# A change to a kernel

A Trainium2 kernel in raw Bass. Each change is traced through the code before it is run; then its result is given, and at the end why.

## The inputs

From the reference program:

~~~python
kernel_name = 'mk_decoder_postln_d1_seqx_r8_9449c5'
~~~

The reference program's inputs, by name, type and shape:

~~~text
x: float32 [32, 64, 128]
ctx_1024: float32 [32, 64, 128]
mask_BxS2_bf1: bool [32, 64]
L0_attn_beta: float32 [16]
L0_attn_Wq: float32 [128, 128]
L0_attn_bq: float32 [128]
L0_attn_Wk: float32 [128, 128]
L0_attn_bk: float32 [128]
L0_attn_Wv: float32 [128, 128]
L0_attn_bv: float32 [128]
L0_attn_Wo: float32 [128, 128]
L0_attn_bo: float32 [128]
L0_xattn_W_q: float32 [128, 128]
L0_xattn_W_kv: float32 [128, 256]
L0_xattn_W_c: float32 [128, 128]
L0_ffn_w_gate: float32 [128, 8]
L0_ffn_c_fc: float32 [8, 128, 384]
L0_ffn_c_proj: float32 [8, 192, 128]
~~~

## The kernel

This version passes the check below. Parts that the changes do not touch are left out, as marked.

~~~python
from contextlib import ExitStack
import numpy as np
import concourse.bass as bass
from concourse import mybir
ALU = mybir.AluOpType
ACT = mybir.ActivationFunctionType
AX = mybir.AxisListType
F32 = mybir.dt.float32
BF16 = mybir.dt.bfloat16
U32 = mybir.dt.uint32
U8 = mybir.dt.uint8
S, B, C = 32, 64, 128
N = S * B
H, D = 16, 8
T = 128
NT = N // T
CT = 4
CH = CT * T
NC = N // CH
G = 4
I = H // G
V9 = D + 1
HV = H * V9
# ... lines 24 to 27 left out
UW = UT * T
E, K2, CAP = 8, 2, 512
F = 192
FR = F - 128
ROW = C + 2
EPS = 1e-5
SP_SLOTS, POOL_SLOTS = range(0, 4), range(4, J)
YS = 6
# ... lines 36 to 46 stand in the diff
    k = np.zeros((128, K_COLS), np.float32)
    k[:, K_ID:K_ID + 128] = np.eye(128)
    k[:, K_TRI:K_TRI + 128] = np.triu(np.ones((128, 128)), 1)
    s = np.arange(S)
    k[:, K_CAUSAL:K_CAUSAL + S] = (s[None, :] >= (np.arange(128) % S)[:, None])
    w = (1.0 / np.float32(10000.0) ** (np.arange(1, D + 1, 2, dtype=np.float32) / np.float32(D))).astype(np.float32)
    d = HEAD_MAJOR % D
    angle = np.arange(1, B + 1, dtype=np.float32)[None, :] * w[d // 2][:, None]
    sign = np.where(d % 2 == 0, -1.0, 1.0)[:, None]
    scale = 1.0 / np.sqrt(np.float64(D))
    k[:, K_COSQ:K_COSQ + B] = np.cos(angle) * scale
    k[:, K_SINQ:K_SINQ + B] = np.sin(angle) * sign * scale
    k[:, K_COSK:K_COSK + B] = np.cos(angle)
    k[:, K_SINK:K_SINK + B] = np.sin(angle) * sign
    k[:, K_RANK:K_RANK + E] = E - np.arange(E)
    k[0, K_BASE:K_BASE + E] = CAP * np.arange(E)
    k[:, K_LIM:K_LIM + E] = CAP * (np.arange(E) + 1)
    rest = np.float64(-1e9)
    for r in range(3):
        bits = np.array([rest], np.float32).view(np.uint32) & np.uint32(0xFFFF0000)
        part = bits.view(np.float32)[0]
        for p in (r, 64 + r):
            k[p, K_COEF:K_COEF + 3] = (1.0, part, -part)
# ... lines 70 to 78 stand in the diff
def decoder_layer(nc, xT_d, ctxT_d, mask_d, maskT_d, cols_d, w1_d, w2_d, wg_d, fc_d, proj_d, const_d, dest_d, blank_d, out):
    with ExitStack() as ctx:
        def sb(name, shape, dt=F32):
            return ctx.enter_context(nc.sbuf_tensor(name, shape, dt))
        def sem(name):
            return ctx.enter_context(nc.semaphore(name))
        slots_d = nc.dram_tensor("slots_d", (E * CAP, ROW), F32, kind="Internal").ap()
        picks_d = nc.dram_tensor("picks_d", (K2 * N, C), F32, kind="Internal").ap()
        xT = sb("xT", [128, N])
        ctxT = sb("ctxT", [128, N])
        x1T = sb("x1T", [128, N])
# ... lines 90 to 93 left out
        pj0 = sb("pj0", [128, E, C])
        pj1 = sb("pj1", [128, E, C])
        cst = sb("cst", [128, K_COLS])
# ... lines 97 to 99 left out
        dest = sb("dest", [128, NT, K2], U32)
        blank = sb("blank", [128, ROW])
        tri = sb("tri", [128, 128], BF16)
        ones = sb("ones", [128, 128], BF16)
        nrow = sb("nrow", [128, N], BF16)
        mcol8 = sb("mcol8", [128, NT], U8)
        mcol = sb("mcol", [128, NT])
        wide = sb("wide", [128, 2, J, CH])
        VB = sb("VB", [128, 2, 2 * CT, G, HV])
        vn = sb("vn", [128, 2, CT, H, V9])
        soft = sb("soft", [128, 4, CH])
        work = sb("work", [128, 4, CH])
        ra = sb("ra", [128, 2, CH])
        rb = sb("rb", [128, 2, CH])
        qT2 = sb("qT2", [128, 2, CH])
        early = sb("early", [128, max(N + 2 * UT * CH, NT * K2 * ROW)])
        x1n = sb("x1n", [128, 2, UT, C])
        x2T = sb("x2T", [128, CH])
# ... lines 118 to 121 left out
        mv = sb("mv", [128, 3 * NT, 2])
        lnv = sb("lnv", [128, 3 * NT])
        r0 = sb("r0", [128, 3 * NT])
        r1 = sb("r1", [128, 3 * NT])
# ... lines 126 to 128 left out
        mx2 = sb("mx2", [128, 2, H])
        mparts = sb("mparts", [128, 2, 2 * H], BF16)
        mT = sb("mT", [128, 2, 2 * H], BF16)
        negE = sb("negE", [128, H], BF16)
        fcs = fc[:, :, :].rearrange("p e f -> p (e f)")
        pjs = pj0[:, :, :].rearrange("p e f -> p (e f)")
        SETS = [[soft[:, n, :] for n in range(4)],
                [fcs[:, n * CH:(n + 1) * CH] for n in range(4)],
                [fcs[:, 4 * CH:5 * CH], fcs[:, 5 * CH:6 * CH], pjs[:, 0:CH], pjs[:, CH:2 * CH]],
                [ra[:, 0, :], ra[:, 1, :], rb[:, 0, :], rb[:, 1, :]],
                [x1T[:, n * CH:(n + 1) * CH] for n in range(4)]]
        xlin, ebuf, lbuf, wbuf = ([SETS[n % 5][k] for n in range(2 * NC)] for k in range(4))
        qs, ks = ([work[:, 2 * n + i, :] for i in range(2)] for n in range(2))
        xb = early[:, 0:N]
        P1 = [early[:, N + i * UT * CH:N + (i + 1) * UT * CH].rearrange("p (r i j s) -> p r i j s", r=R2, i=UT, j=J) for i in range(2)]
        xrow = early[:, 0:NT * K2 * ROW].rearrange("p (t k n) -> p t k n", t=NT, k=K2)
        kT2 = [pj[:, :, :].rearrange("p e f -> p (e f)")[:, i * CH:(i + 1) * CH] for pj in (pj1, pj0) for i in range(2)]
# ... lines 146 to 149 left out
        et = [wflat[:, e * CT * ROW:(e + 1) * CT * ROW].rearrange("p (j n) -> p j n", j=CT) for e in range(E)]
        YB = E * CT * ROW
        ys = [wflat[:, YB + e * CT * C:YB + (e + 1) * CT * C].rearrange("p (j n) -> p j n", j=CT) for e in range(YS)]
        xeT = [ra[:, 0, :], ra[:, 1, :]]
        sil = [soft[:, 2 * i:2 * i + 2, :] for i in range(2)]
        hid = [work[:, 2 * i:2 * i + 2, :] for i in range(2)]
        vflat = VB[:, :, :, :, :].rearrange("p a x g v -> p (a x g v)")
        Y = [vflat[:, k * NT * C:(k + 1) * NT * C].rearrange("p (t c) -> p t c", c=C) for k in range(2)]
        Z = vflat[:, 2 * NT * C:3 * NT * C].rearrange("p (t c) -> p t c", c=C)
        R = vflat[:, 3 * NT * C:4 * NT * C].rearrange("p (t c) -> p t c", c=C)
# ... lines 160 to 165 left out
        pick = sb("pick", [128, K2, CT, E])
        mem = sb("mem", [128, CT, E], BF16)
        taken = sb("taken", [128, NG, E], BF16)
        base = sb("base", [128, E], BF16)
        pos = sb("pos", [128, CT, E])
        pp = sb("pp", [128, K2, CT, E])
        over = sb("over", [128, CT, E])
        slot = sb("slot", [128, NT, K2], U32)
        PA = ctx.enter_context(nc.psum_tensor("PA", [128, 2, 512], F32))
        PB = ctx.enter_context(nc.psum_tensor("PB", [128, 2, 512], F32))
        P4, P5, P6, P7 = (ctx.enter_context(nc.psum_tensor(f"P{i}", [128, 512], F32))[:, :] for i in (4, 5, 6, 7))
        PS2 = [PA, PB]
        ld_x = [sem(f"ld_x{c}") for c in range(NC)]
# ... lines 179 to 185 stand in the diff
        pe_bias, bias_ready, sc_ready, xb_ready = sem("pe_bias"), sem("bias_ready"), sem("sc_ready"), sem("xb_ready")
        rows_ready, mcol_ready = sem("rows_ready"), sem("mcol_ready")
        act_chain, dve_chain, pool_chain = sem("act_chain"), sem("dve_chain"), sem("pool_chain")
        widened_pool = sem("widened_pool")
        widened = [sem(f"widened{i}") for i in range(2)]
        pe_qk, pe_v, pe_s1, pe_pv1, pe_out1, pe_t1 = (sem(n) for n in ("pe_qk", "pe_v", "pe_s1", "pe_pv1", "pe_out1", "pe_t1"))
        sp_abs, sp_lin, sp_exp, sp_ln, sp_w, sp_done = (sem(n) for n in ("sp_abs", "sp_lin", "sp_exp", "sp_ln", "sp_w", "sp_done"))
        v_copied = sem("v_copied")
        vb1_in = [sem(f"vb1_in{i}") for i in range(2)]
        vb2_in = [sem(f"vb2_in{i}") for i in range(2)]
        p1_ready, rden1, o_norm1, o_ready1 = sem("p1_ready"), sem("rden1"), sem("o_norm1"), sem("o_ready1")
        mv1, r01, shift1, norm1, x1T_ready = sem("mv1"), sem("r01"), sem("shift1"), sem("norm1"), sem("x1T_ready")
        pe_k, k_evac, k_done, pe_q, q_evac, q_done, pe_q0, q0_mul, q0_done = (
            sem(n) for n in ("pe_k", "k_evac", "k_done", "pe_q", "q_evac", "q_done", "pe_q0", "q0_mul", "q0_done"))
        pe_s2, max_ready, pe_sub, exp_done, pt_ready, pe_pv2 = (
            sem(n) for n in ("pe_s2", "max_ready", "pe_sub", "exp_done", "pt_ready", "pe_pv2"))
        rden2, o_norm2, o_ready2, pe_out2, mv2, r02, shift2, norm2 = (
            sem(n) for n in ("rden2", "o_norm2", "o_ready2", "pe_out2", "mv2", "r02", "shift2", "norm2"))
        pe_t2, x2T_ready, pe_gate, gate_sub, gate_exp, mem_ready, taken_ready, pe_cum, slot_ready = (
            sem(n) for n in ("pe_t2", "x2T_ready", "pe_gate", "gate_sub", "gate_exp", "mem_ready", "taken_ready", "pe_cum", "slot_ready"))
        scattered = sem("scattered")
        et_in = [sem(f"et_in{e}") for e in range(E)]
        pe_te, xeT_ready, pe_h, sil_ready, hid_ready, pe_y, ys_ready = (
            sem(n) for n in ("pe_te", "xeT_ready", "pe_h", "sil_ready", "hid_ready", "pe_y", "ys_ready"))
# ... lines 210 to 216 stand in the diff
        QK_BANK = [P4, P5, P6, PB[:, 0, :], P4, P5, P6, P7]
        def out1(u):
            return (P4, P5)[u % 2]
        def bank2(m):
            return P6 if m == NG - 2 else P4
        def gate_psum(m):
            n = GROUPS[m][1]
            return (P6 if m == NG - 1 else P5)[:, CT * E:(CT + n) * E].rearrange("p (t e) -> p t e", e=E)
        def cum_psum(m):
            return P5[:, 0:GROUPS[m][1] * E].rearrange("p (t e) -> p t e", e=E)
        def behind(k, off):
            return [m for m, (t0, n) in enumerate(GROUPS) if k == t0 + n - 1 + off]
        pv2 = P7[:, 0:I * G * V9]
        def due(k, off):
            return [(k - off) // CT] if k >= off and (k - off) % CT == 0 and (k - off) // CT < NC else []
        def table(key_col):
            return cst[:, None, key_col:key_col + B].to_broadcast([128, CH // B, B])
        def by_s(ap):
            return ap.rearrange("p (s b) -> p s b", b=B)
        def widened_count(w):
            return 16 * (J * (w // 2 + 1) - (len(POOL_SLOTS) if w % 2 == 0 else 0))
# ... lines 238 to 244 stand in the diff
                for k in range(K2):
# ... lines 246 to 251 stand in the diff
            return PA[:, 0, :], PA[:, 1, :], P6[:, :]
        block = ctx.enter_context(nc.Block())
        @block.sync
        def _(sp):
            w1_v = w1_d.rearrange("p (a n) -> p a n", a=4)
            sp.dma_start(w1[:, 0:2, :], w1_v[:, 0:2, :]).then_inc(ld_wqk, 16)
            sp.dma_start(xT[:, 0:CH], xT_d[:, 0:CH]).then_inc(ld_x[0], 16)
            sp.dma_start(w1[:, 2:4, :], w1_v[:, 2:4, :]).then_inc(ld_wvo, 16)
            for c in range(1, NC):
                sp.dma_start(xT[:, c * CH:(c + 1) * CH], xT_d[:, c * CH:(c + 1) * CH]).then_inc(ld_x[c], 16)
            def widen(w):
                src, b = (qs[w % 2] if w < NC else kT2[w - NC]), w % 2
                if w < NC:
                    sp.wait_ge(sp_done, 2 * w + 1)
                else:
                    sp.wait_ge(k_done, w - NC + 1)
                if w < 2:
                    sp.wait_ge(z_wide[w], 1)
                elif w < NC + 2:
                    sp.wait_ge(pe_s1, UPC * (w - 1))
                else:
                    sp.wait_ge(pe_s2, CT * (w - 1 - NC))
                for j in (SP_SLOTS if w == 0 else range(J)):
                    sp.dma_start(wide[j:128:8, b, j, :], src[j:128:8, :]).then_inc(widened[b], 16)
            def place1(c):
                sp.wait_ge(v_copied, c + 1)
                if c == 0:
                    sp.wait_ge(z_vb[0], 1)
                if c >= 2:
                    sp.wait_ge(pe_pv1, UPC * (c - 1))
                x = (c % 2) * CT
                for g in range(G):
                    sp.dma_start(VB[32 * g:32 * g + 32, 0, x:x + CT, g, :],
                                 vn[32 * g:32 * g + 32, c % 2, :, :, :].rearrange("p i h v -> p i (h v)")).then_inc(vb1_in[c % 2], 16)
            def place2(c):
                b = (c + 1) % 2
                sp.wait_ge(v_copied, NC + c + 1)
                if c == 0:
                    sp.wait_ge(z_vb[1], 1)
                elif c == 1:
                    sp.wait_ge(pe_pv1, NU)
                else:
                    sp.wait_ge(pe_pv2, CT * (c - 1))
                for g in range(G):
                    for k in range(2):
                        a = 32 * (2 * (g // 2) + k)
                        sp.dma_start(VB[32 * g:32 * g + 32, b, k:2 * CT:2, g, :],
# ... lines 299 to 305 left out
            place1(2)
            place1(3)
            widen(4)
            place2(0)
            widen(5)
            place2(1)
            widen(6)
# ... lines 313 to 336 stand in the diff
            def link(ins):
                chain[0] += 1
                ins.then_inc(pool_chain, 1)
                pool.wait_ge(pool_chain, chain[0])
            def softplus_rest(c, r):
                n = 2 * c + r
                pool.wait_ge(sp_exp, n + 1)
                link(pool.tensor_scalar(wbuf[n], ebuf[n], 1.0, 1.0, ALU.mult, ALU.add))
                link(pool.tensor_scalar(wbuf[n], wbuf[n], -1.0, 1.0, ALU.mult, ALU.add))
                pool.tensor_tensor(wbuf[n], ebuf[n], wbuf[n], ALU.add).then_inc(sp_w, 1)
            def rope_sum(s, cos, sin, dst):
                pool.tensor_tensor(by_s(ra[:, s, :]), by_s(ra[:, s, :]), table(cos), ALU.mult)
                link(pool.tensor_tensor(by_s(rb[:, s, :]), by_s(rb[:, s, :]), table(sin), ALU.mult))
                return pool.tensor_tensor(dst, ra[:, s, :], rb[:, s, :], ALU.add)
# ... lines 351 to 372 left out
            pool.tensor_scalar(nrow[:, :], mask8, col(K_COEF + 2), col(K_COEF + 1), ALU.mult, ALU.add).then_inc(rows_ready, 1)
            pool.wait_ge(ld_mcol, 16)
            pool.tensor_scalar(mcol[:, :], mcol8[:, :], 1.0, 0.0, ALU.mult, ALU.add).then_inc(mcol_ready, 1)
            for c in range(NC):
                rope_k(c)
            rope_q(1)
            rope_q(2)
            for b in range(2):
                pool.wait_ge(widened[b], widened_count(NC + b))
            pool.memset(pj1[0:64, :, :], 0.0).then_inc(z_pj, 1)
# ... lines 383 to 397 stand in the diff
            def link(ins):
                chain[0] += 1
                ins.then_inc(act_chain, 1)
                act.wait_ge(act_chain, chain[0])
            act.dma_start(cols[:, :], cols_d).then_inc(ld_cols, 16)
            act.dma_start(cst[:, :], const_d).then_inc(ld_cst, 16)
            act.preload_act_table_set("natural_log_exp_and_others")
            act.wait_ge(ld_cols, 16)
            link(act.activation(scol[:, 3:4], cols[:, 0:1], ACT.Exp, scale=-1.0))
            link(act.mul(scol[:, 0:1], scol[:, 3:4], float(D) ** -0.5))
            for r in range(2):
                act.activation(scol[:, 1 + r:2 + r], cols[:, 1 + r:2 + r], ACT.Copy, scale=scol[:, 0:1]).then_inc(sc_ready, 1)
            act.wait_ge(sc_ready, 2)
            def softplus(c, r):
# ... lines 412 to 415 left out
                act.activation(ebuf[n], QK_BANK[n], ACT.Abs, scale=scol[:, 0:1], bias=scol[:, 1 + r:2 + r]).then_inc(sp_abs, 1)
                act.activation(xlin[n], QK_BANK[n], ACT.Identity, scale=scol[:, 0:1], bias=scol[:, 1 + r:2 + r]).then_inc(sp_lin, 1)
                if n == 0:
                    act.wait_ge(pe_bias, 1)
                    act.activation(obias[:, :], PB[:, 1, 0:1], ACT.Identity, bias=cols[:, 3:4]).then_inc(bias_ready, 1)
                act.wait_ge(sp_abs, n + 1)
                act.activation(ebuf[n], ebuf[n], ACT.Exp, scale=-1.0).then_inc(sp_exp, 1)
                act.wait_ge(sp_exp, n + 1)
                act.activation(lbuf[n], ebuf[n], ACT.Ln, bias=1.0).then_inc(sp_ln, 1)
            def v_copy(n, bank):
# ... lines 426 to 432 left out
                act.copy(vn[:, n % 2, :, :, 0:D], bank[:, :].rearrange("p (i h d) -> p i h d", i=CT, h=H)).then_inc(v_copied, 1)
            def norm1_start(u):
# ... lines 435 to 437 left out
                link(act.activation(lnv[:, a:b], mv[:, a:b, 1], ACT.Ln, bias=col(K_COEF + 3)))
                act.activation(r0[:, a:b], lnv[:, a:b], ACT.Exp, scale=-0.5).then_inc(r01, 1)
            def apply1(u):
# ... lines 441 to 443 left out
                for i in range(UT):
                    t = UT * u + i
                    ins = act.activation(x1n[:, u % 2, i, :], out1(u)[:, i * T:(i + 1) * T], ACT.Identity,
                                         scale=rstd[:, t:t + 1], bias=shift[:, t:t + 1])
# ... lines 448 to 455 left out
            def k_copy(c, half):
# ... lines 457 to 461 left out
                act.copy((ra, rb)[half][:, c % 2, :], (P6 if c == 0 else P7)[:, :]).then_inc(k_evac, 1)
# ... lines 463 to 471 left out
            v_copy(0, P7)
            act.dma_start(w2[:, :, :], w2_d.rearrange("p (a n) -> p a n", a=6)).then_inc(ld_w2, 16)
            act.dma_start(mask8, mask_d.to_broadcast([128, N])).then_inc(ld_mask, 16)
            for c in range(1, NC):
                softplus(c, 0)
                softplus(c, 1)
                if c == 1:
                    v_copy(1, P7)
                    act.dma_start(ctxT[:, :], ctxT_d).then_inc(ld_ctx, 16)
            act.dma_start(mcol8[:, :], maskT_d).then_inc(ld_mcol, 16)
            act.dma_start(blank[:, :], blank_d).then_inc(ld_blank, 16)
            act.dma_start(dest[:, :, :], dest_d.rearrange("p (t k) -> p t k", k=K2)).then_inc(ld_dest, 16)
            for k in range(2, NU + 5):
# ... lines 485 to 490 left out
                if k == 4:
                    v_copy(2, P7)
                    v_copy(3, P7)
                if k == NU + 1:
                    v_copy(NC, P7)
                if k == NU + 2:
                    v_copy(NC + 1, P7)
# ... lines 498 to 500 left out
                    apply1(k - 3)
                if 5 <= k <= 7:
                    k_copy(k - 4, 1)
                if 2 <= k <= NU + 1:
                    norm1_start(k - 2)
                if k == 5:
# ... lines 507 to 515 stand in the diff
                    act.wait_ge(mcol_ready, 1)
                if t >= 2:
                    act.wait_ge(pt_ready, t - 1)
                act.activation(SC[t % 2][:, :, :], PS2[t % 2][:, :, :].rearrange("p a (h b) -> p (a h) b", b=B), ACT.Exp,
                               scale=mcol[:, t:t + 1]).then_inc(exp_done, 1)
            def norm2_start(m):
                t0, n = GROUPS[m]
                a, b = NT + t0, NT + t0 + n
                act.wait_ge(mv2, t0 + n)
                link(act.activation(lnv[:, a:b], mv[:, a:b, 1], ACT.Ln, bias=col(K_COEF + 3)))
                act.activation(r0[:, a:b], lnv[:, a:b], ACT.Exp, scale=-0.5).then_inc(r02, 1)
            def apply2(m):
                t0, n = GROUPS[m]
                act.wait_ge(shift2, m + 1)
                for i in range(n):
                    t = NT + t0 + i
                    act.activation(xrow[:, t0 + i, :, 0:C], bank2(m)[:, None, i * T:(i + 1) * T].to_broadcast([128, K2, C]), ACT.Identity,
                                   scale=rstd[:, t:t + 1], bias=shift[:, t:t + 1]).then_inc(norm2, 1)
            def x2T_copy(m):
                n = GROUPS[m][1]
# ... lines 536 to 538 left out
                act.copy(x2T[:, 0:n * T], bank2(m)[:, 0:n * T]).then_inc(x2T_ready, 1)
            def gate_exp_step(m):
                n = GROUPS[m][1]
                act.wait_ge(gate_sub, m + 1)
                act.activation(ge[:, 0:n, :], gl[:, 0:n, :], ACT.Exp).then_inc(gate_exp, 1)
            for k in range(NT + 6):
# ... lines 545 to 563 left out
                if k == 1:
                    act.wait_ge(sp_done, 2 * NC)
                    act.dma_start(fc[:, :, :], fc_d.rearrange("p (e f) -> p e f", e=E)).then_inc(ld_fc, 16)
                    act.dma_start(wg[:, :], wg_d).then_inc(ld_wg, 16)
                if k == 8:
                    for b in range(2):
                        act.wait_ge(widened[b], widened_count(NC + b))
                    act.dma_start(pj1[64:128, :, :], proj_d[:, 128:F, :].rearrange("e p n -> p e n")).then_inc(ld_pj, 16)
                if k == 13:
                    for b in range(2):
                        act.wait_ge(widened[b], widened_count(NC + 2 + b))
                    act.dma_start(pj0[:, :, :], proj_d[:, 0:128, :].rearrange("e p n -> p e n")).then_inc(ld_pj, 16)
            def xeT_copy(e):
                act.wait_ge(pe_te, e + 1)
                if e >= 2:
                    act.wait_ge(pe_h, e - 1)
                act.copy(xeT[e % 2], P4[:, :]).then_inc(xeT_ready, 1)
            def silu(e):
                act.wait_ge(pe_h, e + 1)
                if e >= 2:
                    act.wait_ge(hid_ready, e - 1)
# ... lines 585 to 612 stand in the diff
                    for t in range((c - 1) * CT, c * CT - (CT // 2 if c == NC else 0)):
                        act.activation(R[:, t, :], Z[:, t, :], ACT.Identity, scale=rstd[:, 2 * NT + t:2 * NT + t + 1],
                                       bias=shift[:, 2 * NT + t:2 * NT + t + 1]).then_inc(norm3, 1)
        @block.tensor
        def _(pe):
            def project_qk(n):
                c, r = divmod(n, 2)
# ... lines 620 to 626 left out
                pe.matmul(QK_BANK[n][:, :], w1[:, r, :], xT[:, c * CH:(c + 1) * CH], start=True, stop=True).then_inc(pe_qk, 1)
            def project_v(n, bank):
# ... lines 629 to 631 left out
                for i in range(CT):
                    t = c * CT + i
                    ins = pe.matmul(bank[:, i * C:(i + 1) * C], src[:, t * T:(t + 1) * T], w, start=True, stop=True)
                ins.then_inc(pe_v, 1)
            def scores1(u):
# ... lines 637 to 645 left out
                for i2 in range(UT):
                    for g in range(G):
                        for r in range(R2):
                            a = (i * UT + i2) * T + g * S
# ... lines 650 to 697 left out
            def project_k(c, half):
# ... lines 699 to 706 left out
                pe.matmul((P6 if c == 0 else P7)[:, :], w2[:, 2 + half, :], ctxT[:, c * CH:(c + 1) * CH], start=True, stop=True).then_inc(pe_k, 1)
# ... lines 708 to 758 left out
            def project_q(c, half):
# ... lines 760 to 765 left out
                pe.matmul(P6[:, :], w2[:, half, :], x1T[:, c * CH:(c + 1) * CH], start=True, stop=True).then_inc(pe_q, 1)
# ... lines 767 to 804 left out
            def values2(t):
# ... lines 806 to 809 left out
                if t:
                    pe.wait_ge(o_norm2, t)
# ... lines 812 to 820 left out
            def project_out2(m):
                t0, n = GROUPS[m]
                pe.wait_ge(o_ready2, t0 + n)
# ... lines 824 to 828 left out
                elif m == NG - 1:
                    pe.wait_ge(x2T_ready, NG - 2)
# ... lines 831 to 838 left out
            def turn2(m):
                t0, n = GROUPS[m]
                pe.wait_ge(norm2, t0 + n)
# ... lines 842 to 844 left out
            def gate(m):
                if m == 0:
                    pe.wait_ge(ld_wg, 16)
                    pe.wait_ge(q0_done, 1)
                elif m == NG - 1:
                    pe.wait_ge(x2T_ready, NG - 1)
# ... lines 851 to 853 left out
                for i in range(GROUPS[m][1]):
                    ins = pe.matmul(gate_psum(m)[:, i, :], x2T[:, i * T:(i + 1) * T], wg[:, :], start=True, stop=True)
                ins.then_inc(pe_gate, 1)
            def count(m):
                n = GROUPS[m][1]
                o = cum_psum(m)
                pe.wait_ge(mem_ready, m + 1)
                pe.wait_ge(gate_sub, min(m + 1, NG - 1))
# ... lines 862 to 865 left out
                pe.matmul(o, ones[:, :], base[:, None, :].to_broadcast([128, n, E]), start=False, stop=True, skip_group_check=True)
                for q in range(m):
                    pe.matmul(o, ones[:, :], taken[:, q:q + 1, :].to_broadcast([128, n, E]), start=False, stop=True, skip_group_check=True)
                for j in range(n - 1):
                    ins = pe.matmul(o[:, j + 1:n, :], ones[:, :], mem[:, j:j + 1, :].to_broadcast([128, n - 1 - j, E]),
# ... lines 871 to 899 left out
            def turn_rows(e):
# ... lines 901 to 903 left out
                for j in range(CT):
                    ins = pe.transpose(P4[:, j * T:(j + 1) * T], et[e][:, j, 0:C], ident)
                ins.then_inc(pe_te, 1)
            def hidden(e):
                if e == 0:
                    pe.wait_ge(ld_fc, 16)
                pe.wait_ge(xeT_ready, e + 1)
                if e >= 2:
                    pe.wait_ge(hid_ready, e - 1)
                pa, pg, pm = expert_psum(e)
                x = xeT[e % 2]
                pe.matmul(pa, fc[:, e, 0:128], x, start=True, stop=True)
                pe.matmul(pg, fc[:, e, 128:256], x, start=True, stop=True)
                pe.matmul(pm[0:64, :], fc[:, e, 256:320], x, start=True, stop=True)
                pe.matmul(pm[64:128, :], fc[:, e, 320:384], x, start=True, stop=True).then_inc(pe_h, 1)
            def expert_out(e):
                if e == 0:
                    pe.wait_ge(ld_pj, 32)
                else:
                    pe.wait_ge(ys_ready, CT * e)
                pe.wait_ge(hid_ready, e + 1)
                for j in range(CT):
                    o = P7[:, j * C:(j + 1) * C]
# ... lines 927 to 941 stand in the diff
            def link(ins):
                chain[0] += 1
                ins.then_inc(dve_chain, 1)
                dve.wait_ge(dve_chain, chain[0])
            dve.memset(VB[:, 0, :, :, :], 0.0).then_inc(z_vb[0], 1)
            dve.memset(vn[:, :, :, :, D:V9], 1.0).then_inc(vn_ones, 1)
            dve.memset(wide[:, 1, :, :], 0.0).then_inc(z_wide[1], 1)
            def softplus(c, r):
# ... lines 950 to 952 left out
                link(dve.scalar_tensor_tensor(xlin[n], xlin[n], 0.0, lbuf[n], ALU.max, ALU.add))
# ... lines 954 to 961 left out
                else:
                    link(dve.tensor_scalar(wbuf[n], ebuf[n], 1.0, -1.0, ALU.add, ALU.add))
                    link(dve.tensor_tensor(wbuf[n], ebuf[n], wbuf[n], ALU.subtract))
                dve.tensor_tensor((qs, ks)[r][c % 2], xlin[n], wbuf[n], ALU.add).then_inc(sp_done, 1)
            def causal(u):
# ... lines 967 to 971 left out
                dve.tensor_tensor(P1[u % 2][:, :, :, :, :].rearrange("p r i j s -> p (r i j) s"),
                                  PA[:, :, :].rearrange("p r (a s) -> p (r a) s", s=S),
                                  cst[:, None, K_CAUSAL:K_CAUSAL + S].to_broadcast([128, R2 * UT * J, S]), ALU.mult).then_inc(p1_ready, 1)
            def tail1(u):
# ... lines 976 to 979 left out
                for i in range(UT):
                    ins = dve.tensor_tensor(O[:, u % 2, i, :, :, :].rearrange("p g i d -> p i g d"), pv[:, i * I:(i + 1) * I, :, 0:D],
                                            rden[:, u % 2, i * I:(i + 1) * I, :, None].to_broadcast([128, I, G, D]), ALU.mult)
# ... lines 983 to 985 left out
                    dve.wait_ge(pe_out1, u - 3)
                dve.transpose(OT[:, u % 4, :], O[:, u % 2, :, :, :, :].rearrange("p t g i d -> p (t g i d)")).then_inc(o_ready1, 1)
            def moments1(u):
                dve.wait_ge(pe_out1, u + 1)
                for i in range(UT):
                    ins = dve.bn_stats(stats[:, UT * u + i, :], out1(u)[:, i * T:(i + 1) * T])
# ... lines 992 to 1000 stand in the diff
            def newton1(u):
                dve.wait_ge(r01, u + 1)
                newton(UT * u, UT * (u + 1)).then_inc(shift1, 1)
            def residual1(c):
                dve.wait_ge(bias_ready, 1)
                dve.wait_ge(ld_x[c], 16)
                dve.tensor_scalar(xb[:, c * CH:(c + 1) * CH], xT[:, c * CH:(c + 1) * CH], obias[:, 0:1], None, ALU.add).then_inc(xb_ready, 1)
# ... lines 1008 to 1014 left out
            for k in range(NU + 3):
# ... lines 1016 to 1033 left out
                if k == 5:
                    dve.memset(ones[:, :], 1.0).then_inc(ones_ready, 1)
                    dve.tensor_copy(tri[:, :], cst[:, K_TRI:K_TRI + 128]).then_inc(ones_ready, 1)
                    dve.tensor_copy(negE[:, :], cst[:, K_NEG:K_NEG + H]).then_inc(ones_ready, 1)
                    dve.tensor_copy(base[:, :], cst[:, K_BASE:K_BASE + E]).then_inc(ones_ready, 1)
            dve.wait_ge(ld_dest, 16)
            dve.tensor_copy(xrow[:, :, :, C].bitcast(U32), dest[:, :, :])
            dve.wait_ge(rows_ready, 1)
            for hf in range(2):
                ba, bb = ((P4, P5), (P6, P7))[hf]
                w = CH // 2
                cos, sin = (cst[:, None, a:a + B].to_broadcast([128, w // B, B]) for a in (K_COSQ, K_SINQ))
                ta, tb = soft[:, 0, hf * w:(hf + 1) * w], soft[:, 1, hf * w:(hf + 1) * w]
                dve.wait_ge(pe_q0, 2 * hf + 1)
                dve.tensor_tensor(by_s(ta), by_s(ba[:, 0:w]), cos, ALU.mult).then_inc(q0_mul, 1)
                dve.wait_ge(pe_q0, 2 * hf + 2)
                dve.tensor_tensor(by_s(tb), by_s(bb[:, 0:w]), sin, ALU.mult).then_inc(q0_mul, 1)
                dve.wait_ge(q0_mul, 2 * hf + 2)
                dve.tensor_tensor(qT2[:, 0, hf * w:(hf + 1) * w], ta, tb, ALU.add).then_inc(q0_done, 1)
# ... lines 1053 to 1057 left out
            def divide(t):
                dve.wait_ge(rden2, t + 1)
                dve.tensor_tensor(O[:, t % 2, 0, :, :, :].rearrange("p g i d -> p i g d"), pv[:, :, :, 0:D],
                                  rden[:, t % 2, 0:I, :, None].to_broadcast([128, I, G, D]), ALU.mult).then_inc(o_norm2, 1)
            def turn_out(t):
                dve.wait_ge(o_norm2, t + 1)
                if t >= 2 * CT:
                    dve.wait_ge(pe_out2, t - 2 * CT + 1)
                dve.transpose(OT[:, (t // 2) % 4, (t % 2) * T:(t % 2 + 1) * T],
                              O[:, t % 2, 0, :, :, :].rearrange("p g i d -> p (g i d)")).then_inc(o_ready2, 1)
            def moments2(m):
                t0, n = GROUPS[m]
                dve.wait_ge(pe_out2, t0 + n)
# ... lines 1071 to 1073 left out
                for i in range(n):
                    dve.bn_aggr(mv[:, NT + t0 + i, :], stats[:, NT + t0 + i, :]).then_inc(mv2, 1)
# ... lines 1076 to 1091 left out
            def over_e(ap, n):
                return ap[:, 0:n, None].to_broadcast([128, n, E])
            def const_e(a, n):
                return cst[:, None, a:a + E].to_broadcast([128, n, E])
            def route_a(m):
                n = GROUPS[m][1]
# ... lines 1098 to 1102 left out
                link(dve.scalar_tensor_tensor(gt[:, 0:n, :], gl[:, 0:n, :], 0.0, const_e(K_RANK, n), ALU.is_ge, ALU.mult))
                link(dve.tensor_reduce(g1[:, 0:n], gt[:, 0:n, :], AX.X, ALU.max))
                link(dve.tensor_tensor(pick[:, 0, 0:n, :], const_e(K_RANK, n), over_e(g1, n), ALU.is_equal))
            def route_b(m):
                t0, n = GROUPS[m]
                dve.wait_ge(gate_exp, m + 1)
                link(dve.scalar_tensor_tensor(gs[:, 0:n, :], pick[:, 0, 0:n, :], -2.0, ge[:, 0:n, :], ALU.mult, ALU.add))
                link(dve.tensor_reduce(gm[:, 0:n], gs[:, 0:n, :], AX.X, ALU.max))
                link(dve.tensor_tensor(gt[:, 0:n, :], gs[:, 0:n, :], over_e(gm, n), ALU.is_equal))
                link(dve.tensor_tensor(gt[:, 0:n, :], gt[:, 0:n, :], const_e(K_RANK, n), ALU.mult))
# ... lines 1113 to 1116 left out
                dve.tensor_tensor(mem[:, 0:n, :], pick[:, 0, 0:n, :], pick[:, 1, 0:n, :], ALU.add).then_inc(mem_ready, 1)
                link(dve.tensor_reduce(g1[:, 0:n], ge[:, 0:n, :], AX.X, ALU.add))
                w = xrow[:, t0:t0 + n, :, C + 1]
                link(dve.reciprocal(w[:, :, 0], g1[:, 0:n]))
                dve.tensor_tensor(w[:, :, 1], w[:, :, 0], gm[:, 0:n], ALU.mult)
                if m < NG - 1:
                    dve.wait_ge(mem_ready, m + 1)
                    with nc.allow_low_precision("small whole numbers"):
                        dve.tensor_reduce(taken[:, m, :], mem[:, 0:n, :].rearrange("p t e -> p e t"), AX.X, ALU.add).then_inc(taken_ready, 1)
            def route_c(m):
                t0, n = GROUPS[m]
# ... lines 1128 to 1130 left out
                link(dve.scalar_tensor_tensor(pos[:, 0:n, :], over[:, 0:n, :], UNUSED, cum, ALU.mult, ALU.add))
                link(dve.tensor_tensor(pp[:, :, 0:n, :], pos[:, None, 0:n, :].to_broadcast([128, K2, n, E]), pick[:, :, 0:n, :], ALU.mult))
                with nc.allow_low_precision("whole numbers, one of eight not zero"):
                    dve.tensor_reduce(slot[:, t0:t0 + n, :].rearrange("p t k -> p k t"), pp[:, :, 0:n, :], AX.X, ALU.add).then_inc(slot_ready, 1)
            for k in range(NT + 8):
# ... lines 1136 to 1145 left out
                for m in behind(k, 4):
                    dve.wait_ge(r02, m + 1)
                    newton(NT + GROUPS[m][0], NT + sum(GROUPS[m])).then_inc(shift2, 1)
                for m in behind(k, 8):
                    route_c(m)
                for m in behind(k, 6):
                    route_a(m)
                for m in behind(k, 7):
                    route_b(m)
# ... lines 1155 to 1172 stand in the diff
                    for t in range(a, b):
# ... lines 1174 to 1180 stand in the diff
                                  ALU.subtract, ALU.mult).then_inc(last_half, 1)
def _lay_out(i):
    f = lambda n: np.asarray(i[n])
    p, swap = HEAD_MAJOR, HEAD_MAJOR ^ 1
    wq, wkv = f("L0_xattn_W_q"), f("L0_xattn_W_kv")
    wk, wv = wkv[:, :C], wkv[:, C:]
    fc = f("L0_ffn_c_fc")
    fc = np.concatenate([fc[:, :, 0:128], fc[:, :, F:F + 128], fc[:, :, 128:F], fc[:, :, F + 128:]], axis=2)
    k, dest, blank = constants()
    mask = np.ascontiguousarray(f("mask_BxS2_bf1")).view(np.uint8).reshape(N)
    return {
        "xT": np.ascontiguousarray(f("x").transpose(2, 1, 0).reshape(C, N)),
        "ctxT": np.ascontiguousarray(f("ctx_1024").transpose(2, 0, 1).reshape(C, N)),
        "mask": mask.reshape(1, N),
        "maskT": np.ascontiguousarray(mask.reshape(NT, T).T),
        "cols": np.stack([np.repeat(f("L0_attn_beta"), D)[p], f("L0_attn_bq")[p], f("L0_attn_bk")[p], f("L0_attn_bo"), f("L0_attn_bv")],
                         axis=1),
        "w1": np.concatenate([f("L0_attn_Wq").T[:, p], f("L0_attn_Wk").T[:, p], f("L0_attn_Wv").T, f("L0_attn_Wo").T], axis=1),
        "w2": np.concatenate([wq[:, p], wq[:, swap], wk[:, p], wk[:, swap], wv, f("L0_xattn_W_c")], axis=1),
        "wg": f("L0_ffn_w_gate"),
        "fc": np.ascontiguousarray(fc.transpose(1, 0, 2).reshape(C, E * 2 * F)),
        "proj": f("L0_ffn_c_proj"),
        "consts": k, "dest": dest, "blank": blank,
    }
def kernel(**inputs):
# ... lines 1206 to 1209 left out
    for name, a in _lay_out(inputs).items():
        a = np.ascontiguousarray(a)
        arrays[f"in_{name}"] = a
        args.append(nc.dram_tensor(f"in_{name}", a.shape, mybir.dt.from_np(a.dtype), kind="ExternalInput").ap())
    out = nc.dram_tensor("out_0", (S, B, C), F32, kind="ExternalOutput").ap()
# ... lines 1215 to 1217 left out
~~~

## The check

Each version is built for the chip and then run in the instruction-level simulator with its race detector on. The run must end, and the outputs must be finite and agree with the reference within bounds. A version can fail by a data race, a semaphore race, a deadlock, NaN or inf, wrong values, a read of memory that it has not written, or a refusal by the build. The simulator fills memory that was never written with NaN and refuses most reads of bytes that still belong to an earlier tile.

## Change 1, to the kernel above

~~~diff
--- before.py
+++ after.py
@@ -36,11 +36,13 @@
 UNUSED = 1e6
 GROUPS = [(0, 4), (4, 4), (8, 4), (12, 2), (14, 2)]
 NG = len(GROUPS)
+WARM = NT * K2 - 9
 K_ID, K_TRI, K_CAUSAL = 0, 128, 256
 K_COSQ, K_SINQ, K_COSK, K_SINK = 288, 352, 416, 480
 K_RANK, K_BASE, K_LIM, K_COEF, K_SLOT = 544, 552, 560, 568, 572
 K_NEG = K_SLOT + J
-K_COLS = K_NEG + H
+K_EPS4 = K_NEG + H
+K_COLS = K_EPS4 + 4
 P_ = np.arange(C)
 HEAD_MAJOR = (8 * (P_ // 64) + P_ % 8) * D + (P_ % 64) // 8
 def constants():
@@ -70,9 +72,10 @@
         rest -= np.float64(part)
     assert rest == 0
     k[:, K_COEF + 3] = EPS
+    k[:, K_EPS4] = 4 * EPS
     k[:, K_SLOT:K_SLOT + J] = (P_[:, None] % 8 == np.arange(J)[None, :])
     k[:, K_NEG:K_NEG + H] = -1.0 * (P_[:, None] % H == np.arange(H)[None, :])
-    dest = (np.arange(NT)[None, :, None] * T + np.arange(T)[:, None, None] + N * np.arange(K2)[None, None, :])
+    dest = (np.arange(NT)[None, :, None] + NT * np.arange(T)[:, None, None] + N * np.arange(K2)[None, None, :])
     blank = np.zeros((128, ROW), np.float32)
     blank.view(np.uint32)[:, C] = int(UNUSED)
     return k, dest.astype(np.uint32).reshape(128, NT * K2), blank
@@ -179,7 +182,7 @@
         ld_wqk, ld_wvo, ld_cst, ld_cols = sem("ld_wqk"), sem("ld_wvo"), sem("ld_cst"), sem("ld_cols")
         ld_ctx, ld_w2, ld_mask, ld_mcol, ld_dest, ld_blank = (
             sem(n) for n in ("ld_ctx", "ld_w2", "ld_mask", "ld_mcol", "ld_dest", "ld_blank"))
-        ld_wg, ld_fc, ld_pj, init_d = sem("ld_wg"), sem("ld_fc"), sem("ld_pj"), sem("init_d")
+        ld_wg, ld_fc, ld_pj, init_d, picks_init = sem("ld_wg"), sem("ld_fc"), sem("ld_pj"), sem("init_d"), sem("picks_init")
         z_wide = [sem(f"z_wide{i}") for i in range(2)]
         z_vb = [sem(f"z_vb{i}") for i in range(2)]
         z_pj, vn_ones, ones_ready = sem("z_pj"), sem("vn_ones"), sem("ones_ready")
@@ -210,7 +213,7 @@
         picked = [sem(f"picked{e}") for e in range(E)]
         y_in = [sem(f"y_in{c}") for c in range(NC)]
         mv3, r03, shift3, norm3, last_half = sem("mv3"), sem("r03"), sem("shift3"), sem("norm3"), sem("last_half")
-        y_sum, stored = sem("y_sum"), sem("stored")
+        stored = sem("stored")
         def col(a, b=None):
             return cst[:, a:(a + 1 if b is None else b)]
         ident = cst[:, K_ID:K_ID + 128]
@@ -238,7 +241,7 @@
         def scatter(pool, m):
             t0, n = GROUPS[m]
             if m == 0:
-                pool.wait_ge(init_d, 32)
+                pool.wait_ge(init_d, 16)
             pool.wait_ge(slot_ready, m + 1)
             pool.wait_ge(norm2, t0 + n)
             for t in range(t0, t0 + n):
@@ -246,6 +249,7 @@
                     pool.indirect_dma_start(out=slots_d, out_offset=bass.IndirectOffsetOnAxis(ap=slot[:, t, k:k + 1], axis=0),
                                             in_=xrow[:, t, k, :], in_offset=None,
                                             bounds_check=E * CAP - 1, oob_is_err=False).then_inc(scattered, 16)
+        picks_v = [picks_d[k * N:(k + 1) * N, :].rearrange("(p t) n -> p t n", t=NT) for k in range(K2)]
         def expert_psum(e):
             if e % 2:
                 return PB[:, 0, :], PB[:, 1, :], P5[:, :]
@@ -313,24 +317,27 @@
             place2(2)
             widen(7)
             place2(3)
+            for m, (t0, n) in enumerate(GROUPS):
+                sp.wait_ge(norm2, t0 + n)
+                for k in range(K2):
+                    sp.dma_start(picks_v[k][:, t0:t0 + n, :], xrow[:, t0:t0 + n, k, 0:C]).then_inc(picks_init, 16)
             sp.wait_ge(scattered, 16 * NT * K2)
             for e in range(E):
                 sp.dma_start(et[e][:, :, :], slots_d[e * CAP:(e + 1) * CAP, :].rearrange("(p j) n -> p j n", j=CT)).then_inc(et_in[e], 16)
             for e in range(E):
                 sp.wait_ge(picked[e], 16 * CT)
             for c in range(NC):
-                for k in range(K2):
-                    sp.dma_start(Y[k][:, c * CT:(c + 1) * CT, :],
-                                 picks_d[k * N + c * CH:k * N + (c + 1) * CH, :].rearrange("(t p) n -> p t n", p=T)).then_inc(y_in[c], 16)
+                sp.dma_start(Y[0][:, c * CT:(c + 1) * CT, :], picks_v[0][:, c * CT:(c + 1) * CT, :]).then_inc(y_in[c], 16)
             out_v = out.rearrange("s b n -> (s b) n").rearrange("(t p) n -> p t n", p=T)
-            for c in range(NC):
-                if c < NC - 1:
-                    sp.wait_ge(norm3, CT * (c + 1))
-                else:
-                    sp.wait_ge(norm3, NT - CT // 2)
-                    sp.wait_ge(last_half, CT // 2)
+            for c in range(NC - 1):
+                sp.wait_ge(norm3, CT * (c + 1))
                 sp.dma_start(out_v[:, c * CT:(c + 1) * CT, :], R[:, c * CT:(c + 1) * CT, :]).then_inc(stored, 16)
-            sp.wait_ge(stored, 16 * NC)
+            h = NT - CT // 2
+            sp.wait_ge(last_half, CT // 2)
+            sp.dma_start(out_v[:, h:NT, :], R[:, h:NT, :]).then_inc(stored, 16)
+            sp.wait_ge(norm3, h)
+            sp.dma_start(out_v[:, NT - CT:h, :], R[:, NT - CT:h, :]).then_inc(stored, 16)
+            sp.wait_ge(stored, 16 * (NC + 1))
         @block.gpsimd
         def _(pool):
             chain = [0]
@@ -383,15 +390,13 @@
             rope_q(3)
             for m in range(NG):
                 scatter(pool, m)
+            pool.wait_ge(picks_init, 16 * K2 * NG)
             for e in range(E):
                 for j in range(CT):
                     pool.wait_ge(ys_ready, CT * e + j + 1)
                     pool.indirect_dma_start(out=picks_d, out_offset=bass.IndirectOffsetOnAxis(ap=et[e][:, j, C:C + 1].bitcast(U32), axis=0),
                                             in_=ys[e % YS][:, j, :], in_offset=None,
                                             bounds_check=K2 * N - 1, oob_is_err=False).then_inc(picked[e], 16)
-            for c in range(NC):
-                pool.wait_ge(y_in[c], 32)
-                pool.tensor_tensor(Z[:, c * CT:(c + 1) * CT, :], Y[0][:, c * CT:(c + 1) * CT, :], Y[1][:, c * CT:(c + 1) * CT, :], ALU.add).then_inc(y_sum, 1)
         @block.scalar
         def _(act):
             chain = [0]
@@ -507,9 +512,6 @@
                     act.wait_ge(ld_blank, 16)
                     act.dma_start(slots_d.rearrange("(p j) n -> p j n", p=128),
                                   blank[:, None, :].to_broadcast([128, E * CAP // 128, ROW])).then_inc(init_d, 16)
-                if k == 6:
-                    act.dma_start(picks_d.rearrange("(p j) n -> p j n", p=128),
-                                  blank[:, None, 0:C].to_broadcast([128, K2 * N // 128, C])).then_inc(init_d, 16)
             def exp2(t):
                 act.wait_ge(pe_sub, t + 1)
                 if t == 0:
@@ -585,28 +587,21 @@
                 pa, pm = expert_psum(e)[0], expert_psum(e)[2]
                 act.activation(sil[e % 2][:, 0, :], pa, ACT.Silu)
                 act.activation(sil[e % 2][64:128, 1, :], pm[0:64, :], ACT.Silu).then_inc(sil_ready, 1)
-            def weigh(e):
-                act.wait_ge(pe_y, e + 1)
-                if e >= YS:
-                    act.wait_ge(picked[e - YS], 16 * CT)
-                for j in range(CT):
-                    act.activation(ys[e % YS][:, j, :], P7[:, j * C:(j + 1) * C], ACT.Copy,
-                                   scale=et[e][:, j, C + 1:C + 2]).then_inc(ys_ready, 1)
             xeT_copy(0)
-            xeT_copy(1)
-            silu(0)
             for e in range(E):
-                if e + 2 < E:
-                    xeT_copy(e + 2)
                 if e + 1 < E:
-                    silu(e + 1)
-                weigh(e)
+                    xeT_copy(e + 1)
+                silu(e)
+            for e in range(E):
+                act.wait_ge(picked[e], 16 * CT)
+            for c in range(NC):
+                act.dma_start(Y[1][:, c * CT:(c + 1) * CT, :], picks_v[1][:, c * CT:(c + 1) * CT, :]).then_inc(y_in[c], 16)
             act.preload_act_table_set("natural_log_exp_and_others")
             for c in range(NC + 1):
                 if c < NC:
                     a, b = 2 * NT + c * CT, 2 * NT + (c + 1) * CT
                     act.wait_ge(mv3, CT * (c + 1))
-                    link(act.activation(lnv[:, a:b], mv[:, a:b, 1], ACT.Ln, bias=col(K_COEF + 3)))
+                    link(act.activation(lnv[:, a:b], mv[:, a:b, 1], ACT.Ln, bias=col(K_EPS4)))
                     act.activation(r0[:, a:b], lnv[:, a:b], ACT.Exp, scale=-0.5).then_inc(r03, 1)
                 if c:
                     act.wait_ge(shift3, c)
@@ -927,15 +922,21 @@
                     pe.matmul(o, hid[e % 2][:, 0, j * T:(j + 1) * T], pj0[:, e, :], start=True, stop=False)
                     ins = pe.matmul(o, hid[e % 2][:, 1, j * T:(j + 1) * T], pj1[:, e, :], start=False, stop=True)
                 ins.then_inc(pe_y, 1)
+            pe.wait_ge(o_norm2, NT)
+            for n in range(WARM, NT * K2 + 1):
+                pe.wait_ge(scattered, 16 * n)
+                for _ in range(1 if n < NT * K2 else 2):
+                    pe.matmul(P7[:, :], ident, cst[:, 0:512], start=True, stop=True)
             turn_rows(0)
+            hidden(0)
             turn_rows(1)
-            hidden(0)
+            hidden(1)
             for e in range(E):
                 if e + 2 < E:
                     turn_rows(e + 2)
-                if e + 1 < E:
-                    hidden(e + 1)
                 expert_out(e)
+                if e + 2 < E:
+                    hidden(e + 2)
         @block.vector
         def _(dve):
             chain = [0]
@@ -992,9 +993,9 @@
                 link(ins)
                 for i in range(UT):
                     dve.bn_aggr(mv[:, UT * u + i, :], stats[:, UT * u + i, :]).then_inc(mv1, 1)
-            def newton(a, b):
+            def newton(a, b, eps=EPS):
                 link(dve.tensor_tensor(r1[:, a:b], r0[:, a:b], r0[:, a:b], ALU.mult))
-                link(dve.scalar_tensor_tensor(r1[:, a:b], mv[:, a:b, 1], EPS, r1[:, a:b], ALU.add, ALU.mult))
+                link(dve.scalar_tensor_tensor(r1[:, a:b], mv[:, a:b, 1], eps, r1[:, a:b], ALU.add, ALU.mult))
                 link(dve.tensor_scalar(r1[:, a:b], r1[:, a:b], -0.5, 1.5, ALU.mult, ALU.add))
                 link(dve.tensor_tensor(rstd[:, a:b], r1[:, a:b], r0[:, a:b], ALU.mult))
                 return dve.scalar_tensor_tensor(shift[:, a:b], mv[:, a:b, 0], -1.0, rstd[:, a:b], ALU.mult, ALU.mult)
@@ -1155,18 +1156,31 @@
             dve.wait_ge(pe_pv2, NT)
             for i in range(2):
                 link(dve.memset(hid[i][0:64, 1, :], 0.0))
-            for e in range(E):
-                pa, pg, pm = expert_psum(e)
+            def gated(e):
+                pg, pm = expert_psum(e)[1:]
                 dve.wait_ge(sil_ready, e + 1)
                 if e >= 2:
                     dve.wait_ge(pe_y, e - 1)
-                dve.tensor_tensor(hid[e % 2][:, 0, :], sil[e % 2][:, 0, :], pg, ALU.mult)
-                dve.tensor_tensor(hid[e % 2][64:128, 1, :], sil[e % 2][64:128, 1, :], pm[64:128, :], ALU.mult).then_inc(hid_ready, 1)
+                dve.scalar_tensor_tensor(hid[e % 2][:, 0, :], sil[e % 2][:, 0, :], 2.0, pg, ALU.mult, ALU.mult)
+                dve.scalar_tensor_tensor(hid[e % 2][64:128, 1, :], sil[e % 2][64:128, 1, :], 2.0, pm[64:128, :],
+                                         ALU.mult, ALU.mult).then_inc(hid_ready, 1)
+            def weigh(e):
+                dve.wait_ge(pe_y, e + 1)
+                if e >= YS:
+                    dve.wait_ge(picked[e - YS], 16 * CT)
+                for j in range(CT):
+                    dve.scalar_tensor_tensor(ys[e % YS][:, j, :], P7[:, j * C:(j + 1) * C], et[e][:, j, C + 1:C + 2], et[e][:, j, 0:C],
+                                             ALU.mult, ALU.add).then_inc(ys_ready, 1)
+            gated(0)
+            for e in range(E):
+                if e + 1 < E:
+                    gated(e + 1)
+                weigh(e)
             for c in range(NC + 1):
                 if c < NC:
-                    dve.wait_ge(y_sum, c + 1)
+                    dve.wait_ge(y_in[c], 32)
                     a, b = c * CT, (c + 1) * CT
-                    link(dve.tensor_tensor(Z[:, a:b, :], Z[:, a:b, :], xrow[:, a:b, 0, 0:C], ALU.add))
+                    link(dve.tensor_tensor(Z[:, a:b, :], Y[0][:, a:b, :], Y[1][:, a:b, :], ALU.add))
                     for t in range(a, b):
                         ins = dve.bn_stats(stats[:, 2 * NT + t, :], Z[:, t, :])
                     link(ins)
@@ -1174,7 +1188,7 @@
                         dve.bn_aggr(mv[:, 2 * NT + t, :], stats[:, 2 * NT + t, :]).then_inc(mv3, 1)
                 if c:
                     dve.wait_ge(r03, c)
-                    newton(2 * NT + (c - 1) * CT, 2 * NT + c * CT).then_inc(shift3, 1)
+                    newton(2 * NT + (c - 1) * CT, 2 * NT + c * CT, 4 * EPS).then_inc(shift3, 1)
             dve.wait_ge(shift3, NC)
             for t in range(NT - CT // 2, NT):
                 dve.tensor_scalar(R[:, t, :], Z[:, t, :], mv[:, 2 * NT + t, 0:1], rstd[:, 2 * NT + t:2 * NT + t + 1],
~~~

### Trace

1. Hunks in order.
- Constants: WARM = 16·2 − 9 = 23; the new column K_EPS4 = 572 + 8 + 16 = 596, so K_COLS = 600; `dest` becomes t + 16p + 2048k.
- Semaphores: `picks_init` added, `y_sum` removed; `init_d` wait falls from 32 to 16.
- `picks_v`: DRAM view of picks_d, row k·2048 + 16p + t.
- SP: fills picks_d from xrow per group, loads Y[0] only, splits the last store.
- Pool: waits `picks_init`, and the Z sum is removed.
- ACT: blank fill of picks_d removed, `weigh` removed, loads Y[1], Ln bias K_EPS4.
- PE: warm matmuls into P7 paced by `scattered`; experts reordered.
- DVE: `newton` gains eps, `gated` carries factor 2, `weigh` arrives, and Z = Y[0] + Y[1].

2. Is the row mapping consistent? `dest[p,t,k] = t + 16p + 2048k`. The view "(p t) n -> p t n" with t=16 puts row 16p + t at [p, t]. For p=127, t=15, k=1 both give 2048 + 2047 = 4095. Y[k][p,t] therefore belongs to the token in xrow[p,t], and `out_v` uses token t·128 + p as before. The two views agree.

3. Is the arithmetic equal? `gated` doubles hid, so P7 holds 2y, and `weigh` gives 2wy + x from `et[e][:, j, 0:C]`. Two picks sum to 2(x + Σwy). A dropped pick keeps the fill from `xrow[..., 0:C]`, which is x, matching zero contribution. LayerNorm of a doubled row needs 4·EPS; both `bias=col(K_EPS4)` and `newton(..., 4 * EPS)` supply it. K_EPS4 is written for all partitions. Unused slots hold 1e6 as destination and exceed the bounds check. The values match.

4. Is picks_d ordered? SP issues 5 groups × 2 = 10 fills, each +16, so 160; Pool waits `16 * K2 * NG` = 160, the whole total. xrow is ready by `sp.wait_ge(norm2, t0 + n)`: 4, 8, 12, 14, 16. Then SP and ACT each wait every `picked[e]` at 64, also its total, before loading Y. `y_in[c]` gets 16 from SP and 16 from ACT; DVE waits 32, the total. Nothing here depends on which DMA lands first.

5. `init_d` now has one fill, and its wait is 16. `stored` receives 3 + 2 = 5 stores, 80 = 16·(NC+1). Rows 14–15 wait `last_half` 2 and rows 12–13 wait `norm3` 14; ACT produces 4·3 + 2 = 14. These counts close.

6. Can the expert reorder deadlock? PE: tr0, h0, tr1, h1, tr2, eo0, h2, tr3, eo1, h3. ACT: x0, x1, s0, x2, s1, x3, s2. DVE: g0, g1, w0, g2, w1. The copy x1 needs tr1, behind h0, which needs only x0. eo0 needs g0, which needs s0. x2 needs tr2 and pe_h 1; g1 needs s1; w0 needs eo0. eo1 needs w0 (`ys_ready` 4) and g1. g2 needs s2 behind x3, which needs tr3 and h1, all ahead of eo1. At the end, eo7 needs ys_ready 28 from w6, which needs picked[0]=64, fed by Pool from weigh(0). No cycle shows.

7. Banks: e even uses PA and P6, odd uses PB and P5. h2 overwrites PA after `hid_ready` 1, which follows both the DVE read and, through `sil_ready`, the ACT read. ACT and DVE share no PSUM read at once in `gated`, since pm of expert e is read by ACT before sil_ready, and silu(e+1) uses the other set. eo(e) rewrites P7 after `ys_ready` 4e, the last DVE read. `weigh` has one PSUM tensor, one SBUF tensor and a pointer scalar, within the VectorE limits. ys slot reuse at e ≥ 6 waits for picked[e−6].

8. Warm matmuls write P7. The last DVE read of pv is `divide(15)`, which raises `o_norm2` to 16; `pe.wait_ge(o_norm2, NT)` closes that. `cst[:, 0:512]` is 512 fp32 columns, one bank, already loaded. Is the data path clean? The matmuls read nothing the scatters write, so no data race appears here.

9. Is the wait itself determined? PE runs `pe.wait_ge(scattered, 16 * n)` for n = 23, 24, …, 32: 368, 384, …, 512. Pool issues 32 indirect DMAs, all `.then_inc(scattered, 16)`. Inside `scatter` the only printed waits are `init_d`, `slot_ready` and `norm2`; none waits for an earlier scatter. Groups have 8, 8, 8, 4, 4 DMAs, so the wait for 368 falls inside group 2, with DMAs 17 to 24 issued back to back. Nothing makes DMA 24 wait for DMA 23, and groups 3 and 4 may be in flight too.

10. Does one queue order the completions? The Trainium skill's DMA page says each of the 16 engines finishes independently, and that with several DMAs in flight on one semaphore an intermediate wait can pass on a later DMA's increments. So 368 can be met by 22 complete DMAs plus parts of others. Only 512 is unambiguous.

11. Do older intermediate waits have the same form? `widened[b]` and `vb1_in[c % 2]` have later DMAs gated behind consumers (`pe_pv1`, `pe_s1`, `pe_s2`). `picked`, `y_in`, `et_in` and `ld_x` are one semaphore per batch, and SP waits `scattered` only at 512. The pacing waits on PE are a new kind: intermediate values of a semaphore with ungated DMAs in flight.

12. Weighing: numbers, row mapping, bank reuse and ordering of the expert loop close. The remaining fault is the set of nine waits at 368 to 496, which different increments can satisfy. It harms no data, since the final 512 follows, but a detector of semaphore races should be expected to report it. The doubt is whether completions of one Pool queue are treated as ordered. The forecast is a semaphore race at the warm loop.

Verdict before the run: it fails with a semaphore race (chance of passing: 30 in 100).

### Result

The version failed with a semaphore race.

~~~text
SemaphoreRace: PE (I-2639) waits for semaphore $196 scattered >= 368, which can be met by Pool (I-342) (incremented it to 16), Pool (I-345) (incremented it to 32), Pool (I-348) (incremented it to 48), Pool (I-351) (incremented it to 64), Pool (I-354) (incremented it to 80), Pool (I-357) (incremented it to 96), Pool (I-360) (incremented it to 112), Pool (I-363) (incremented it to 128), Pool (I-368) (incremented it to 144), Pool (I-371) (incremented it to 160), Pool (I-374) (incremented it to 176), Pool (I-377) (incremented it to 192), Pool (I-380) (incremented it to 208), Pool (I-383) (incremented it to 224), Pool (I-386) (incremented it to 240), Pool (I-389) (incremented it to 256), Pool (I-394) (incremented it to 272), Pool (I-397) (incremented it to 288), Pool (I-400) (incremented it to 304), Pool (I-403) (incremented it to 320), Pool (I-406) (incremented it to 336), Pool (I-409) (incr
~~~

## Trying a fix

Steps 9 and 10 of the trace found this fault. The message, cut off in its list, names the first pacing wait, n = 23 or 368, on PE, met by Pool's `scattered` increments. All nine waits below 512 need their own completion counts, so each DMA after the twenty-third gets one.

~~~diff
--- before.py
+++ after.py
@@ -208,4 +208,5 @@
             sem(n) for n in ("pe_t2", "x2T_ready", "pe_gate", "gate_sub", "gate_exp", "mem_ready", "taken_ready", "pe_cum", "slot_ready"))
         scattered = sem("scattered")
+        scattered_late = [sem(f"scattered_late{i}") for i in range(NT * K2 - WARM)]
         et_in = [sem(f"et_in{e}") for e in range(E)]
         pe_te, xeT_ready, pe_h, sil_ready, hid_ready, pe_y, ys_ready = (
@@ -249,5 +250,6 @@
                     pool.indirect_dma_start(out=slots_d, out_offset=bass.IndirectOffsetOnAxis(ap=slot[:, t, k:k + 1], axis=0),
                                             in_=xrow[:, t, k, :], in_offset=None,
-                                            bounds_check=E * CAP - 1, oob_is_err=False).then_inc(scattered, 16)
+                                            bounds_check=E * CAP - 1, oob_is_err=False).then_inc(
+                                                scattered if t * K2 + k < WARM else scattered_late[t * K2 + k - WARM], 16)
         picks_v = [picks_d[k * N:(k + 1) * N, :].rearrange("(p t) n -> p t n", t=NT) for k in range(K2)]
         def expert_psum(e):
@@ -322,5 +324,7 @@
                 for k in range(K2):
                     sp.dma_start(picks_v[k][:, t0:t0 + n, :], xrow[:, t0:t0 + n, k, 0:C]).then_inc(picks_init, 16)
-            sp.wait_ge(scattered, 16 * NT * K2)
+            sp.wait_ge(scattered, 16 * WARM)
+            for s in scattered_late:
+                sp.wait_ge(s, 16)
             for e in range(E):
                 sp.dma_start(et[e][:, :, :], slots_d[e * CAP:(e + 1) * CAP, :].rearrange("(p j) n -> p j n", j=CT)).then_inc(et_in[e], 16)
@@ -925,5 +929,8 @@
             pe.wait_ge(o_norm2, NT)
             for n in range(WARM, NT * K2 + 1):
-                pe.wait_ge(scattered, 16 * n)
+                if n == WARM:
+                    pe.wait_ge(scattered, 16 * WARM)
+                else:
+                    pe.wait_ge(scattered_late[n - WARM - 1], 16)
                 for _ in range(1 if n < NT * K2 else 2):
                     pe.matmul(P7[:, :], ident, cst[:, 0:512], start=True, stop=True)
~~~

`scattered` now ends at 368 with 23 DMAs, and nine semaphores end at 16 each, so every wait of PE and SP asks for a total. SP still waits for all 32 scatters. The new risks are nine more semaphores within the core's 256, with `scattered` already at $196, a left-out wait for 512 that could now never be met, and a second fault hidden until now. The printed counts close, which favours passing. Chance of passing: 83 in 100.

The patched version passed the check.

The pass confirms that waits for whole totals end the report; the patched version was not run on a chip. The patch cures the fault and keeps the paced warm matmuls. It gives up nine semaphores, and each later pace waits for one particular DMA. "All nine waits below 512 need their own completion counts" is wrong: the wait for 368 keeps `scattered`, and the nine serve n = 24 to 32. The printed lines show no other place to mend.

## Why change 1 failed

The deciding rule comes from the Trainium skill's DMA page: the 16 engines finish independently, and with several DMAs in flight on one semaphore an intermediate count does not tell which DMA landed. In the printed lines no later scatter is ordered after the wait for 368 or after the scatters which that wait counts. Before the change, the printed lines waited for `scattered` only at its total, on SP.

A chip would not be harmed, as the code settles: the paced matmuls read only `ident` and `cst` and write P7 after `o_norm2`, and the failing version's wait for 512 precedes `turn_rows(0)`.

The trace in hindsight. Steps 9 and 10 decided it, and they hold. Step 6 is false in "h0, which needs only x0": `hidden(0)` also waits `pe.wait_ge(ld_fc, 16)`; the finding is unaffected. The 596 and 600 of step 1 rest on J = 8, whose line is left out. The result settles the doubt in step 12 for these waits: the detector does not treat the increments of Pool's scatters on `scattered` as ordered. The patched version leaves the row mapping, arithmetic and expert loop of steps 2 to 7 unchanged, and it passes in the simulator.

To carry over. When a change adds a wait at an intermediate count of a semaphore, check that each increment the wait does not count is ordered after the wait, or after the increments that it counts. If one is ordered after neither and different increments can then satisfy the wait, the wait is a semaphore race, even when it merely paces harmless work.
